# A change to a kernel

A Trainium2 kernel in raw Bass. Each change is traced through the code before it is run; then its result is given, and at the end why.

## The inputs

From the reference program:

~~~python
kernel_name = 'mk_gps_d1_gnn_r8_0c1124'
~~~

The reference program's inputs, by name, type and shape:

~~~text
x: float32 [2500, 512]
src: int32 [80000]
dst: int32 [80000]
L0_gnn_W_e: float32 [8, 512, 64]
L0_gnn_W_r: float32 [8, 512, 64]
L0_gnn_a: float32 [8, 320]
L0_mix_W_in: float32 [512, 512]
L0_mix_b_in: float32 [512]
L0_mix_Wq: float32 [64, 32]
L0_mix_Wk: float32 [64, 32]
L0_mix_Wv: float32 [64, 64]
L0_mix_W_out: float32 [512, 512]
L0_mix_b_out: float32 [512]
L0_ffn_gate_w: float32 [8, 512]
L0_ffn_w1: float32 [8, 256, 512]
L0_ffn_w2: float32 [8, 512, 256]
L0_ffn_w3: float32 [8, 256, 512]
L0_ffn_sw1: float32 [256, 512]
L0_ffn_sw2: float32 [512, 256]
~~~

## The kernel

This version passes the check below. Parts that the changes do not touch are left out, as marked.

~~~python
import concourse.bass as bass
from concourse import mybir
from contextlib import ExitStack
F32 = mybir.dt.float32
BF16 = mybir.dt.bfloat16
I32 = mybir.dt.int32
ALU = mybir.AluOpType
ACT = mybir.ActivationFunctionType
AX = mybir.AxisListType
N, E, F, HEADS, D = 2500, 80000, 512, 8, 64
SLICE, EXPERTS, INNER = 32, 8, 256
P = 128
L = 125
NB = N // L
KF = F // P
GROUP = 2
GE = GROUP * P
CHUNKS = P // HEADS
STRIP = P // KF
MAX_GROUPS = (E + NB * (GE - 1)) // GE
PIECE_GROUPS = -(-MAX_GROUPS // CHUNKS)
GROUPS = PIECE_GROUPS * CHUNKS
ST = GROUPS * GROUP
EP = ST * P
PIECE = EP // CHUNKS
PT = PIECE // P
ROW_BITS = P.bit_length() - 1
ROW_SETS = -(-E // (P * P))
SORT_BITS = ROW_BITS * 2 + (ROW_SETS - 1).bit_length()
LANE_AFTER = [m % 2 for m in range(SORT_BITS - ROW_BITS)]
EDGE_COLS = E // P
V_SETS = 3
V_ROWS = GROUPS // V_SETS
# ... lines 34 to 40 stand in the diff
R = D // KF
PARTS = 3
PART_LOADS = 4
EW = F + HEADS
RECS = 4
RESIDUAL_STORES = 5
BIG = 1e38
# ... lines 48 to 50 left out
    def link(ins):
        count[0] += 1
        ins.then_inc(sem, 1)
        eng.wait_ge(sem, base + count[0])
    link.count = count
# ... lines 56 to 75 left out
def in_turns(eng, turns, steps, bufs):
    last = max(behind for behind, _ in steps)
# ... lines 78 to 99 left out
def clear_semaphores(nc, sems):
    with nc.Block() as block:
        @block.gpsimd
        def _(pool):
# ... lines 104 to 110 stand in the diff
            return ctx.enter_context(nc.sbuf_tensor(name, shape, dt))
        def ps(name, shape):
            return ctx.enter_context(nc.psum_tensor(name, shape, F32))
        sems = []
# ... lines 115 to 118 left out
        def of_space(size, dt=F32):
            taken[0] += size
            part = space[:, taken[0] - size:taken[0]]
# ... lines 122 to 129 left out
        src_i, dst_i = early[:, 0:EDGE_COLS].bitcast(I32), early[:, EDGE_COLS:2 * EDGE_COLS].bitcast(I32)
# ... lines 131 to 136 left out
        spread = early[0:V_ROWS, 0:2 * GROUPS].rearrange("p (i c v) -> p i c v", i=2, c=V_SETS)
        merged_i = early[0:V_ROWS, 0:V_SETS * GE].bitcast(I32).rearrange("p (c x) -> p c x", c=V_SETS)
        key_i, source_i = (early[:, V_SETS * GE + h * ST:V_SETS * GE + (h + 1) * ST].bitcast(I32) for h in range(2))
        source = early[:, V_SETS * GE + 2 * ST:V_SETS * GE + 3 * ST]
        ids_begin = V_SETS * GE + 3 * ST
        local_b = early[0:V_ROWS, ids_begin:ids_begin + V_SETS * GE // 2].bitcast(BF16).rearrange("p (c x) -> p c x", c=V_SETS)
        row_of = of_space(ST).rearrange("p (v j) -> p v j", j=GROUP)
        row_parts = [of_space(PARTS * EW // 2)[0:L, :].bitcast(BF16).rearrange("p (s c) -> p s c", s=PARTS) for h in range(2)]
        late = sb("sort_rows", [P, KF * F])
        by_row = [late[:, h * WIDE:(h + 1) * WIDE].rearrange("p (a x) -> p a x", x=P) for h in range(2)]
        upper = late[:, 2 * WIDE:2 * WIDE + WIDE // 2].rearrange("p (a x) -> p a x", x=P // 2)
        block_row = late[:, 5 * WIDE // 2:5 * WIDE // 2 + GROUPS]
        source_of = late[0:V_ROWS, 0:V_SETS * GE].bitcast(I32).rearrange("p (c x) -> p c x", c=V_SETS)
        w_out = late[:, :].rearrange("p (k f) -> p k f", k=KF)
        final = by_row[0]
        w_v = sb("w_v", [P, KF, F])
        qt_all, kt_all = sb("qt_all", [P, 2, N]), sb("kt_all", [P, 2, N])
        flat_q, flat_k = (one[:, :, :].rearrange("p g n -> p (g n)") for one in (qt_all, kt_all))
        w_in_t = flat_q[:, 0:KF * F].rearrange("p (c f) -> p c f", c=KF)
        w_in = flat_k[:, 0:KF * F].rearrange("p (k f) -> p k f", k=KF)
# ... lines 157 to 172 left out
        head_row_i, head_row = sb("head_row_i", [P, 1], I32), sb("head_row", [P, 1])
# ... lines 174 to 177 left out
        parity_i, parity = sb("parity_i", [P, 1], I32), sb("parity", [P, 1])
# ... lines 179 to 184 left out
        v_iota, row_iota = sb("v_iota", [P, V_SETS]), sb("row_iota", [P, ROW_SETS])
        passed, moved = sb("passed", [P, V_SETS, NB - 1]), sb("moved", [P, V_SETS, NB - 1])
        block_of, group_of, beyond = sb("block_of", [P, V_SETS]), sb("group_of", [P, V_SETS]), sb("beyond", [P, V_SETS])
        ends = sb("list_ends", [1, 2], I32)
# ... lines 189 to 191 left out
        iotas_ready, consts_ready, ends_set, edges_in, zeroed = (sem(n) for n in ("iotas_ready", "consts_ready", "ends_set", "edges_in", "zeroed"))
        w_in_in, mix_in, w_r_in, w_e_in, a_in, w_out_in = (sem(n) for n in ("w_in_in", "mix_in", "w_r_in", "w_e_in", "a_in", "w_out_in"))
# ... lines 194 to 200 left out
        pick_set, keys_picked, map_done, merged_out = (sem(n) for n in ("pick_set", "keys_picked", "map_done", "merged_out"))
# ... lines 202 to 211 left out
        block = block_ctx.enter_context(nc.Block())
# ... lines 213 to 222 left out
        @block.sync
        def _(sp):
            sp.dma_start(src_i, a["src"].rearrange("(p t) -> p t", t=EDGE_COLS)).then_inc(edges_in, 16)
            sp.dma_start(dst_i, a["dst"].rearrange("(p t) -> p t", t=EDGE_COLS)).then_inc(edges_in, 16)
            x_rows = a["x"].rearrange("(t p) f -> p t f", p=L)
            for i in range(X_PARTS):
# ... lines 229 to 236 stand in the diff
                sp.wait_ge(u_set, t + 1)
                sp.dma_start(tab_v[cols(t), :], row_v[t % 2][0:L, :]).then_inc(rows_out[t % 2], 16)
# ... lines 239 to 245 stand in the diff
                sp.wait_ge(rows_out[h], 48 * (NB // 2))
            sp.wait_ge(qk_done, NB)
            sp.wait_ge(merged_out, 64)
            per = NB // PART_LOADS
            for i in range(PART_LOADS):
                sp.dma_start(parts[:, i * per:(i + 1) * per, :, :].rearrange("p b s c -> p b (s c)"),
                             tab_parts[i * per * L:(i + 1) * per * L, :].rearrange("(b p) c -> p b c", p=L)).then_inc(parts_in, 16)
            sp.wait_ge(parts_in, 16 * PART_LOADS)
        @block.gpsimd
        def _(pool):
            g_ = nc.gpsimd
            g_.memset(wqk2[:, :], 0.0)
            g_.memset(wv2[:, :], 0.0).then_inc(zeroed, 1)
            g_.iota(row[:, :], pattern=[[1, P]], base=0, channel_multiplier=0, allow_small_or_imprecise_dtypes=True).then_inc(iotas_ready, 1)
            g_.iota(col[:, :], pattern=[[1, 1]], base=0, channel_multiplier=1, allow_small_or_imprecise_dtypes=True).then_inc(iotas_ready, 1)
            g_.memset(ones[:, :], 1.0).then_inc(consts_ready, 1)
            g_.memset(eps[:, :], 1e-5)
            g_.iota(parity_i[:, :], pattern=[[1, 1]], base=0, channel_multiplier=1).then_inc(iotas_ready, 1)
            g_.iota(row_iota[:, :], pattern=[[P, ROW_SETS]], base=0, channel_multiplier=1, allow_small_or_imprecise_dtypes=True).then_inc(iotas_ready, 1)
            g_.iota(v_iota[:, :], pattern=[[V_ROWS, V_SETS]], base=0, channel_multiplier=1, allow_small_or_imprecise_dtypes=True).then_inc(iotas_ready, 1)
# ... lines 266 to 272 stand in the diff
            g_.tensor_scalar(half_prd, a_row[:, :, 4, :], 0.5, None, ALU.mult).then_inc(square_link, 1)
            pool.wait_ge(fold_kept, 2)
            pool.wait_ge(w_e_in, 16 * KF)
            g_.tensor_tensor(product[0], w_e, a_part(0), ALU.mult).then_inc(product_set, 1)
            g_.tensor_tensor(product[1], w_e, a_part(1), ALU.mult).then_inc(product_set, 1)
            pool.wait_ge(w_r_in, 16 * KF)
            pool.wait_ge(term_set, 1)
            g_.tensor_tensor(product[0], w_r, a_part(2), ALU.mult).then_inc(product_set, 1)
# ... lines 281 to 283 left out
            def square(t):
# ... lines 285 to 288 left out
                g_.tensor_tensor(in_place_order(squares[0:L, t % 2, :]), h_r, h_r, ALU.mult).then_inc(square_link, 1)
                pool.wait_ge(square_link, t + 2)
                flat = squares[0:L, t % 2, :].rearrange("p (h d) -> p h d", h=HEADS)
                g_.tensor_tensor(flat, flat, half_prd[0:L, :, :], ALU.mult).then_inc(squares_set, 1)
            def subtract(t, part):
                if part == 0:
# ... lines 295 to 297 left out
                    g_.tensor_tensor(rest[0:L, t % 2, :], row_v[t % 2][0:L, 0:F], row_parts[t % 2][:, 0, 0:F], ALU.subtract).then_inc(rest1_set, 1)
                else:
                    pool.wait_ge(part1_set, t + 1)
                    g_.tensor_tensor(rest[0:L, t % 2, :], rest[0:L, t % 2, :], row_parts[t % 2][:, 1, 0:F], ALU.subtract).then_inc(rest2_set, 1)
            for t in range(NB):
                square(t)
                subtract(t, 0)
                if t >= 1:
                    subtract(t - 1, 1)
            subtract(NB - 1, 1)
        @block.vector
        def _(dve):
# ... lines 310 to 317 left out
            rows = [late[:, h * WIDE:(h + 1) * WIDE] for h in range(2)]
            v.memset(rows[0][:, EDGE_COLS:WIDE], float(PAD_RECORD))
# ... lines 320 to 324 left out
            v.tensor_scalar(limit[:, :], row[:, 1:NB + 1], float(L * KEY), None, ALU.mult)
            v.tensor_scalar(first_head[:, :], row[0:1, :], float(SLICE), None, ALU.is_lt)
            v.tensor_scalar(head_row_i[:, :], head_row_i[:, :], D.bit_length() - 1, None, ALU.logical_shift_right)
# ... lines 328 to 333 left out
            v.tensor_tensor(of_even[:, :], ones[:, :], of_odd[:, :], ALU.subtract)
            dve.wait_ge(edges_in, 32)
            link(v.scalar_tensor_tensor(rows[0][:, 0:EDGE_COLS], src_i, float(KEY), dst_i, ALU.mult, ALU.add))
# ... lines 337 to 392 left out
            def table():
# ... lines 394 to 396 left out
                link(v.tensor_tensor(count[:, :], head_count[:, :], tail_count[:, 0:NB], ALU.subtract))
# ... lines 398 to 437 left out
            def normalize(t, done):
                v.tensor_scalar(xn[t % 2][:, :], x_sb[:, t, :], moments[:, t, 0:1], rstd[:, t:t + 1], ALU.subtract, ALU.mult).then_inc(done, 1)
            def shift_q(t):
# ... lines 441 to 444 left out
                v.tensor_tensor(q_exp[:, :, :], q, q_max[:, :].unsqueeze(2).broadcast_to([L, HEADS, SLICE]), ALU.subtract).then_inc(q_shifted, 1)
# ... lines 446 to 532 left out
            for t in range(NB):
                dve.wait_ge(mix_done, t + 1)
                v.tensor_tensor(x_sb[:, t, :], (ps_xt, ps_qk, ps_sq)[t % 3][0:L, :], x_sb[:, t, :], ALU.add).then_inc(mix_added, 1)
        @block.tensor
        def _(pe):
# ... lines 538 to 562 left out
            def turn_lanes(m):
                at, sets = m % 2 * ROW_BITS % 2, sets_of(m)
# ... lines 565 to 595 left out
            def spread_table():
                pe.wait_ge(spread_set, 1)
                t_.matmul(ps_mirror[:, 0:GROUPS], ones[0:V_ROWS, :], spread[:, 0, :, :].rearrange("p c v -> p (c v)"), start=True, stop=True)
                t_.matmul(ps_plain[:, 512:512 + GROUPS], ones[0:V_ROWS, :], spread[:, 1, :, :].rearrange("p c v -> p (c v)"), start=True, stop=True).then_inc(spread_done, 1)
# ... lines 600 to 727 left out
        def _(act):
# ... lines 729 to 755 left out
            def reverse_rows(m):
                sets, at = sets_of(m), m % 2 * ROW_BITS % 2
                first = ROW_SETS - 1 if last_merge(m) else 0
                act.wait_ge(rows_sorted, m + 1)
                sc.copy(backward[:, first:sets, :], by_row[at][:, first:sets, ::-1]).then_inc(rows_reversed, 1)
# ... lines 761 to 856 left out
            act.wait_ge(kvw_done, 1)
            act.wait_ge(rows_out[0], 48 * (NB // 2))
            act.wait_ge(rows_out[1], 48 * (NB // 2))
            sc.copy(kvw[:, 0, :], ps_hr[:, :])
# ... lines 861 to 867 stand in the diff
    TURNS = GROUPS // TURN
    assert TURNS * TURN == GROUPS and GROUP == 2 and ID_GROUPS * ID_SETS == TURN
    HALF = EW // 2
    with ExitStack() as ctx:
        def sb(name, shape, dt=F32):
            return ctx.enter_context(nc.sbuf_tensor(name, shape, dt))
        def ps(name, shape, dt=F32):
            return ctx.enter_context(nc.psum_tensor(name, shape, dt))
        def sem(name):
            return ctx.enter_context(nc.semaphore(name))
# ... lines 878 to 880 left out
        ids = [sb(f"edge_ids{s}", [L, ID_GROUPS * GE], BF16) for s in range(ID_SETS)]
        onehot_t = sbs("source_onehot_t", [L, GROUP, P], BF16)
        w, w_abs = rows, sbs("w_abs", [P, KF, GE])
        z = sbs("z", [P, KF, GE])
        score = sbs("score", [P, GE])
        a_abs, prd, minus_prd = sb("a_abs", [P, KF]), sb("prd", [P, KF]), sb("minus_prd", [P, KF])
        tiny, corner = sb("tiny", [P, KF]), sb("corner", [P, KF])
        head_i, head_f = sb("head_i", [P, 1], I32), sb("head_f", [P, 1])
        head_sum, head_weight = sb("head_sum", [P, STRIP]), sb("head_weight", [P, KF, STRIP])
        ps_w = ps("ps_w", [P, KF, GE])
# ... lines 891 to 901 left out
        block = ctx.enter_context(nc.Block())
        @block.sync
        def _(sp):
            for tile, part in ((a_abs, 3), (prd, 4)):
                for h in range(HEADS):
                    sp.dma_start(tile[h * R:(h + 1) * R, :], a["L0_gnn_a"][h, part * D:(part + 1) * D].rearrange("(c r) -> r c", r=R),
# ... lines 908 to 917 stand in the diff
                    sp.wait_ge(score_kept, t * BUFS + (h + 1))
                    for c in range(KF):
                        sp.dma_start(scores[c * HEADS:(c + 1) * HEADS, DS((BUFS * t + h) * GE, GE)],
                                     score[h][c * STRIP:c * STRIP + HEADS, :]).then_inc(score_out[h], 16)
                for h in range(BUFS):
                    sp.wait_ge(score_out[h], t * (16 * KF) + 16 * KF)
                    sp.sem_inc(score_free, 1)
        @block.gpsimd
        def _(pool):
            nc.gpsimd.iota(head_i[:, :], pattern=[[1, 1]], base=0, channel_multiplier=1).then_inc(iota_set, 1)
            for n in range(GROUPS):
                q = n % RING
                if n >= RING:
                    pool.wait_ge(summed, n - RING + 1)
                for j in range(GROUP):
                    tile = n * GROUP + j
                    nc.gpsimd.indirect_dma_start(rows[q][:, j, :], None, tab_v,
                                                 bass.IndirectOffsetOnAxis(ap=edge["dst"][:, tile:tile + 1], axis=0)).then_inc(gathered[q], 16)
        @block.vector
        def _(dve):
# ... lines 938 to 940 left out
            link(v.tensor_scalar(head_i[:, :], head_i[:, :], R.bit_length() - 1, None, ALU.logical_shift_right))
# ... lines 942 to 956 left out
            def locate(n, q, turn):
                at_least(dve, ids_in[q // ID_GROUPS], turn * 16 + 16)
                at_least(dve, expanded, (n - BUFS + 1) * GROUP)
                x = q % ID_GROUPS * GE
                v.tensor_scalar(onehot_t[q % BUFS][:, :, :].rearrange("p j e -> p (j e)"), ids[q // ID_GROUPS][:, x:x + GE], col[0:L, 0:1], None, ALU.is_equal).then_inc(located, 1)
            def differ(n, q, turn, j):
# ... lines 963 to 965 left out
                v.tensor_tensor(w[q % RING][:, j, :].rearrange("p (a b) -> p a b", a=2), rows[q % RING][:, j, :].rearrange("p (a b) -> p a b", a=2),
                                ps_u[j][:, :, 0:HALF], ALU.subtract).then_inc(differed, 1)
# ... lines 968 to 971 left out
            def multiply(n, q, turn):
# ... lines 973 to 975 left out
                for c in range(KF):
                    ins = v.scalar_tensor_tensor(z[h][:, c, :], w_abs[h][:, c, :], corner[:, c:c + 1], w_abs[h][:, c, :], ALU.subtract, ALU.mult)
                ins.then_inc(z_set, 1)
            in_turns(v, TURNS, ((2, differ_first), (2, differ_second), (4, multiply), (0, locate)), TURN)
        @block.tensor
        def _(pe):
            pe.wait_ge(vectors_set, 1)
            pe.wait_ge(parts_in, 16 * PART_LOADS)
            block_of = {}
            def expand(n, q, j, b):
                at_least(pe, located, n + 1)
                at_least(pe, differed, n * GROUP + j - 1)
                for half in range(2):
                    for part in range(PARTS):
                        rows_of_part = parts[:, DS(b, 1), part, half * HALF:(half + 1) * HALF].rearrange("p o c -> p (o c)")
                        ins = nc.tensor.matmul(ps_u[j][:, half, 0:HALF], onehot_t[q % BUFS][:, j, :], rows_of_part, start=part == 0, stop=part == PARTS - 1)
                ins.then_inc(expanded, 1)
            def expand_first(n, q, turn):
                block_of[q] = pe.value_load(group_block[0:1, DS(n, 1)], min_val=0, max_val=NB - 1)
# ... lines 995 to 1004 left out
            def add_heads(n, q, turn):
# ... lines 1006 to 1008 left out
                for c in range(KF):
                    strip = ps_heads[q % 2][c * STRIP:(c + 1) * STRIP, 0:GE]
# ... lines 1011 to 1016 left out
        @block.scalar
        def _(act):
            sc = nc.scalar
            def fetch_ids(n, q, turn):
                if q % ID_GROUPS == 0:
                    at_least(act, located, n - TURN + ID_GROUPS)
                    act.dma_start(ids[q // ID_GROUPS][:, :], local_ids[DS(n, ID_GROUPS), :].rearrange("g x -> (g x)").partition_broadcast(L)).then_inc(ids_in[q // ID_GROUPS], 16)
            def magnitudes(n, q, turn):
                h = q % BUFS
                at_least(act, turned, n + 1)
                at_least(act, z_set, n - BUFS + 1)
                sc.activation(w_abs[h][:, :, :], ps_w[:, :, :], ACT.Abs).then_inc(abs_set, 1)
            def keep_scores(n, q, turn):
                at_least(act, summed, n + 1)
# ... lines 1031 to 1047 stand in the diff
        carries, carry_p = sb("carries", [HEADS, CHUNKS, 2]), sb("carry_p", [P, 2])
        BATCH = 4
        batches = [(i, min(BATCH, PT - i)) for i in range(0, PT, BATCH)]
        STRETCH = 4 * BATCH
        stretches = [(i * P, min(i + STRETCH, PT) * P) for i in range(0, PT, STRETCH)]
        ps_t = [ctx.enter_context(nc.psum_tensor(f"ps_weight_t{h}", [P, BATCH, P], F32)) for h in range(2)]
        scores_in = [sem(f"scores_in{k}") for k in range(KF)]
        link_s, ends_set, ends_out, pieces_in = sem("softmax_link"), sem("ends_set"), sem("ends_out"), sem("pieces_in")
        carries_set, carries_out, carry_in = sem("carries_set"), sem("carries_out"), sem("carry_in")
        shifted, exped = sem("shifted"), sem("exped")
        turned, kept = [sem(f"weights_turned{h}") for h in range(2)], [sem(f"weights_kept{h}") for h in range(2)]
        block = ctx.enter_context(nc.Block())
        @block.sync
        def _(sp):
            for k, part in enumerate(score_parts):
                sp.dma_start(part, scores[k * HEADS:(k + 1) * HEADS, :].rearrange("h (c x) -> (h c) x", c=CHUNKS)).then_inc(scores_in[k], 16)
            sp.wait_ge(ends_set, 1)
            sp.dma_start(carry[0:P, :], ends[:, :]).then_inc(ends_out, 16)
            sp.wait_ge(ends_out, 16)
            sp.dma_start(pieces[:, :, :], carry[0:P, :].rearrange("(h c) k -> h c k", c=CHUNKS)).then_inc(pieces_in, 16)
            sp.wait_ge(carries_set, 1)
# ... lines 1069 to 1081 stand in the diff
            v.tensor_tensor_scan(in_first, reset[:, 0:PIECE], floor, 0.0, ALU.add, ALU.max)
            link(v.tensor_tensor_scan(in_last[:, ::-1], reset[:, 1:PIECE + 1][:, ::-1], floor, 0.0, ALU.add, ALU.max))
            v.tensor_copy(ends[:, 2:3], in_first[:, PIECE - 1:PIECE])
            v.tensor_copy(ends[:, 3:4], in_last[:, 0:1])
            for k in range(1, KF):
                dve.wait_ge(scores_in[0], 16)
# ... lines 1088 to 1113 stand in the diff
                act.wait_ge(shifted, n + 1)
                nc.scalar.activation(alpha[:, begin:end], alpha[:, begin:end], ACT.Exp).then_inc(exped, 1)
                for b, (i, size) in enumerate(batches):
                    if begin <= i * P < end:
                        act.wait_ge(turned[b % 2], b // 2 + 1)
                        for x in range(size):
                            ins = nc.scalar.copy(weights[:, :, i + x, :], ps_t[b % 2][:, x, :].rearrange("p (h c) -> p c h", h=HEADS))
                        ins.then_inc(kept[b % 2], 1)
        @block.tensor
        def _(pe):
            for b, (i, size) in enumerate(batches):
                pe.wait_ge(exped, i // STRETCH + 1)
                if b >= 2:
                    pe.wait_ge(kept[b % 2], b // 2)
                for x in range(size):
                    ins = nc.tensor.transpose(ps_t[b % 2][:, x, :], alpha[:, (i + x) * P:(i + x + 1) * P], const["ident"][:, :])
                ins.then_inc(turned[b % 2], 1)
def gather_messages(nc, const, edge, group_block, weights, tab_e, sums, denominators):
    row = const["row"]
# ... lines 1133 to 1135 left out
    with ExitStack() as ctx:
        def sb(name, shape, dt=F32):
            return ctx.enter_context(nc.sbuf_tensor(name, shape, dt))
        def sem(name):
            return ctx.enter_context(nc.semaphore(name))
# ... lines 1141 to 1153 left out
        tile_weights = weights.rearrange("p c i h -> p (c i) h")
        block = ctx.enter_context(nc.Block())
        @block.gpsimd
        def _(pool):
            for n in range(GROUPS):
                q = n % RING
                if n >= RING:
                    pool.wait_ge(messages_set, n - RING + 1)
                for j in range(GROUP):
                    tile = n * GROUP + j
                    nc.gpsimd.indirect_dma_start(rows[q][:, j, :], None, tab_e,
                                                 bass.IndirectOffsetOnAxis(ap=edge["dst"][:, tile:tile + 1], axis=0)).then_inc(gathered[q], 16)
        @block.vector
        def _(dve):
# ... lines 1168 to 1173 left out
            def weigh(n, q, turn):
# ... lines 1175 to 1177 left out
                v.tensor_tensor(onehot[h][:, :, :], node_row[q // RING].unsqueeze(1).broadcast_to([P, GROUP, L]),
                                edge["local"][:, DS(n * GROUP, GROUP)].unsqueeze(2).broadcast_to([P, GROUP, L]), ALU.is_equal)
# ... lines 1180 to 1184 left out
            def add_up(n, q, turn):
                b = dve.value_load(group_block[0:1, DS(n, 1)], min_val=0, max_val=NB - 1)
                at_least(dve, summed, n + 1)
                at_least(dve, added, n)
                total = sums[:, DS(b, 1), :].rearrange("p o f -> p (o f)")
                v.tensor_tensor(total, ps_sum[q % BUFS][:, :], total, ALU.add)
                den = denominators[:, DS(b, 1), :].rearrange("p o h -> p (o h)")
                v.tensor_tensor(den, ps_den[q % BUFS][:, 0:HEADS], den, ALU.add).then_inc(added, 1)
            in_turns(v, TURNS, ((0, weigh), (2, add_up)), TURN)
        @block.tensor
        def _(pe):
            def add_edges(n, q, turn):
                h = q % BUFS
                at_least(pe, messages_set, n + 1)
                at_least(pe, added, n - BUFS + 1)
                for j in range(GROUP):
                    nc.tensor.matmul(ps_sum[h][:, :], onehot[h][:, j, :], messages[h][:, j, :], start=j == 0, stop=j == GROUP - 1)
                    ins = nc.tensor.matmul(ps_den[h][:, 0:HEADS], onehot[h][:, j, :],
                                           tile_weights[:, DS(n * GROUP + j, 1), :].rearrange("p o h -> p (o h)"),
                                           start=j == 0, stop=j == GROUP - 1)
                ins.then_inc(summed, 1)
            in_turns(nc.tensor, TURNS, ((0, add_edges),), TURN)
        @block.scalar
        def _(act):
            act.wait_ge(rows_laid, 1)
            def lay_weights(n, q, turn):
                if q % RING == 0:
                    at_least(act, messages_set, n - RING)
                    nc.scalar.copy(laid[q // RING], tile_weights[:, DS(n * GROUP, RING * GROUP), :].rearrange("p j h -> p (j h)")).then_inc(weights_laid, 1)
            in_turns(nc.scalar, TURNS, ((0, lay_weights),), TURN)
def route_and_share(nc, a, const, ffn, x_sb, sums, denominators, spare, raw_space, idle, tokens, tab_x, tab_r, residual_out, lists):
    ident, tri, ones, row, eps = (const[k] for k in ("ident", "tri", "ones", "row", "eps"))
    IH = INNER // P
    CHUNK = 4
# ... lines 1219 to 1228 left out
    with ExitStack() as ctx:
        def sb(name, shape, dt=F32):
            return ctx.enter_context(nc.sbuf_tensor(name, shape, dt))
        def ps(name, shape):
            return ctx.enter_context(nc.psum_tensor(name, shape, F32))
        def sem(name):
            return ctx.enter_context(nc.semaphore(name))
# ... lines 1236 to 1274 left out
        block = ctx.enter_context(nc.Block())
# ... lines 1276 to 1281 left out
        def _(sp):
            sp.dma_start(gate_rows, a["L0_ffn_gate_w"]).then_inc(s["gate_in"], 16)
            def load(m):
                name, e = MATRICES[m]
                if m >= RAWS:
                    sp.wait_ge(weights_turned, m - RAWS + 1)
                whole = a[name][e, :, :] if name in ("L0_ffn_w1", "L0_ffn_w2", "L0_ffn_w3") else a[name]
                rows = raw[m % RAWS].rearrange("p (k i) -> p k i", k=KF) if wide(m) else raw[m % RAWS].rearrange("p (i f) -> p i f", f=F)
                sp.dma_start(rows, whole.rearrange("(k p) f -> p k f", p=P)).then_inc(loaded[m % RAWS], 16)
            for m in range(RAWS):
                load(m)
            sp.wait_ge(s["filled"], 1)
            for one in lists:
                sp.dma_start(one.rearrange("(p c) o -> p (c o)", c=TOKEN_TILES), fill[:, :]).then_inc(s["fill_out"], 16)
            for m in range(RAWS, len(MATRICES)):
                load(m)
            per = NB // RESIDUAL_STORES
            for i in range(RESIDUAL_STORES):
                sp.wait_ge(s["y_added"], (i + 1) * per)
                sp.dma_start(tab_r[i * per * L:(i + 1) * per * L, :].rearrange("(t p) f -> p t f", p=L), x_sb[:, i * per:(i + 1) * per, :]).then_inc(residual_out, 16)
        @block.gpsimd
        def _(pool):
            nc.gpsimd.memset(fill[:, :], PAD_RECORD).then_inc(s["filled"], 1)
            nc.gpsimd.iota(ids[:, :], pattern=[[L, NB]], base=0, channel_multiplier=1)
            nc.gpsimd.iota(tile_iota[:, :], pattern=[[1, TOKEN_TILES]], base=0, channel_multiplier=0, allow_small_or_imprecise_dtypes=True).then_inc(s["iotas"], 1)
            pool.wait_ge(s["iotas"], 1)
            for n in range(NB):
                pool.wait_ge(s["staged_set"], n + 1)
                nc.gpsimd.dma_start(tab_x[n * L:(n + 1) * L, :], staged[n % STAGED]).then_inc(xn2_out[n % STAGED], 16)
            for q in range(STAGED):
                pool.wait_ge(xn2_out[q], 16 * (NB // STAGED))
            pool.wait_ge(s["fill_out"], 16 * RECS)
            pool.wait_ge(s["slots_set"], 1)
            for t in range(NB):
                j = t % RECS
                if t >= RECS:
                    pool.wait_ge(written[j], 16 * (t // RECS))
                nc.gpsimd.indirect_dma_start(lists[j], bass.IndirectOffsetOnAxis(ap=tokens["slot"][:, t:t + 1], axis=0),
                                             ids[:, t:t + 1], None).then_inc(written[j], 16)
            for j, one in enumerate(lists):
                pool.wait_ge(written[j], 16 * (NB // RECS))
                nc.gpsimd.dma_start(listed[:, j, :], one.rearrange("(c p) o -> c (p o)", p=P)).then_inc(s["listed_in"], 16)
        @block.vector
        def _(dve):
# ... lines 1326 to 1332 left out
            def share_out(c):
                at, heads = slice(c * CHUNK, (c + 1) * CHUNK), slice(c * CHUNK * HEADS, (c + 1) * CHUNK * HEADS)
                by_head = sums[:, at, :].rearrange("p b (h d) -> p (b h) d", d=D)
                link(v.tensor_tensor(by_head, by_head, inverse[:, heads].unsqueeze(2).broadcast_to([L, CHUNK * HEADS, D]), ALU.mult))
            def add_up(c):
                at = slice(c * CHUNK, (c + 1) * CHUNK)
# ... lines 1339 to 1346 left out
            def normalize(c):
# ... lines 1348 to 1351 left out
                for t in tiles(c):
# ... lines 1353 to 1355 left out
                    v.tensor_scalar(staged[t % STAGED], x_sb[:, t, :], moments[:, t, 0:1], rstd[:, t:t + 1], ALU.subtract, ALU.mult).then_inc(s["staged_set"], 1)
# ... lines 1357 to 1380 left out
            v.tensor_tensor(ahead[:, :, :], running[:, :, :], routed[:, :, :], ALU.subtract).then_inc(s["prefix_set"], 1)
# ... lines 1382 to 1398 left out
            for t in range(NB):
                dve.wait_ge(s["y_done"], t + 1)
                v.tensor_tensor(x_sb[:, t, :], ps_y[t % 2][0:L, :], x_sb[:, t, :], ALU.add).then_inc(s["y_added"], 1)
# ... lines 1402 to 1410 left out
        def _(pe):
            t_ = nc.tensor
            def turn_matrix(m):
# ... lines 1414 to 1416 left out
                for half in range(IH):
                    for k in range(KF):
                        at = k * INNER + half * P if wide(m) else half * F + k * P
# ... lines 1420 to 1482 left out
        def _(act):
            sc = nc.scalar
            def keep_matrix(m):
# ... lines 1486 to 1489 left out
                for half in range(IH):
# ... lines 1491 to 1498 left out
                    else:
                        at = (name == "L0_ffn_w3") * INNER + half * P
                        ins = sc.copy(ffn["up"][:, :, e, at:at + P], columns)
                ins.then_inc(weights_kept, 1)
            def deviate(c):
                act.wait_ge(s["var"], c + 1)
                at = slice(c * CHUNK, (c + 1) * CHUNK)
                sc.activation(deviation[:, at], moments[:, at, 1], ACT.Sqrt, bias=eps[0:L, 0:1]).then_inc(s["dev"], 1)
# ... lines 1507 to 1553 left out
def run_experts(nc, const, ffn, tokens, tab_x, tab_r, residual_out, out):
    ident = const["ident"]
    LAST = TOKEN_TILES - 1
    with ExitStack() as ctx:
        def sb(name, shape, dt=F32):
            return ctx.enter_context(nc.sbuf_tensor(name, shape, dt))
        def ps(name):
            return ctx.enter_context(nc.psum_tensor(name, [P, F], F32))
        def sem(name):
            return ctx.enter_context(nc.semaphore(name))
# ... lines 1564 to 1569 left out
        block = ctx.enter_context(nc.Block())
        @block.gpsimd
        def _(pool):
            for t in range(TOKEN_TILES + 3):
                if t < TOKEN_TILES:
                    pool.wait_ge(s["turned"], t + 1)
                    nc.gpsimd.indirect_dma_start(rows[:, :], None, tab_x, bass.IndirectOffsetOnAxis(ap=tokens["id"][:, t:t + 1], axis=0)).then_inc(s["gathered"], 16)
                if t == 2:
                    pool.wait_ge(residual_out, 16 * RESIDUAL_STORES)
                if t >= 3:
                    pool.wait_ge(s["y_set"], t - 1)
                if 2 <= t <= TOKEN_TILES + 1:
                    nc.gpsimd.indirect_dma_start(residual[:, :], None, tab_r, bass.IndirectOffsetOnAxis(ap=tokens["id"][:, t - 2:t - 1], axis=0)).then_inc(s["residual_in"], 16)
                if t >= 3:
                    nc.gpsimd.indirect_dma_start(out, bass.IndirectOffsetOnAxis(ap=tokens["place"][:, t - 3:t - 2], axis=0), y[:, :], None,
                                                 bounds_check=N - 1, oob_is_err=False).then_inc(s["y_out"], 16)
            pool.wait_ge(s["y_out"], 16 * TOKEN_TILES)
        @block.vector
        def _(dve):
            v = nc.vector
            for n in ("turned", "h_turned", "hidden_set", "y_set"):
                dve.sem_inc(s[n], 1)
            def activate(t):
                dve.wait_ge(s["tanh_set"], t + 1)
                v.scalar_tensor_tensor(gate[:, :], gate[:, :], 1.0, ps_up[:, 0:INNER], ALU.add, ALU.mult).then_inc(s["gated"], 1)
                dve.wait_ge(s["gated"], t + 1)
                dve.wait_ge(s["h_turned"], t + 1)
                v.tensor_tensor(hidden[:, :], ps_up[:, INNER:2 * INNER], gate[:, :], ALU.mult).then_inc(s["hidden_set"], 1)
            def add_residual(t):
                dve.wait_ge(s["y_done"], t + 2)
                dve.wait_ge(s["residual_in"], t * 16 + 16)
                if not isinstance(t, int) or t > 0:
                    dve.wait_ge(s["y_out"], t * 16)
                v.tensor_tensor(y[:, :], ps_y[:, :], residual[:, :], ALU.add).then_inc(s["y_set"], 1)
            activate(0)
            activate(1)
            add_residual(0)
            with v.Fori(2, TOKEN_TILES) as t:
                activate(t)
                add_residual(t - 1)
            add_residual(LAST)
        @block.tensor
        def _(pe):
# ... lines 1613 to 1654 left out
        @block.scalar
        def _(act):
# ... lines 1657 to 1677 left out
                keep_x(t + 1)
                keep_hidden(t)
            tanh(LAST)
            keep_hidden(LAST)
# ... lines 1682 to 1688 stand in the diff
    tab_x, tab_r = dram("token_rows_in", [N, F]), dram("residual_rows", [N, F])
    token_lists = [dram(f"token_list{j}", [TOK_ROWS, 1], I32) for j in range(RECS)]
    scores, carry = dram("scores", [KF * HEADS, EP]), dram("carry", [2 * P, 4])
    with ExitStack() as ctx:
        def sb(name, shape, dt=F32):
            return ctx.enter_context(nc.sbuf_tensor(name, shape, dt))
        def sem(name):
            return ctx.enter_context(nc.semaphore(name))
        const = make_constants(nc, sb)
        edge = {"dst": sb("edge_dst", [P, ST], I32), "local": sb("edge_local", [P, ST])}
        group_block = sb("group_block", [1, GROUPS], I32)
        x_sb = sb("x_sb", [L, NB, F])
        assert NB * PARTS * EW <= 2 * (NB * F + CHUNKS * PT * HEADS)
# ... lines 1702 to 1716 stand in the diff
        idle = [edge["local"][:, :], edge["dst"][:, :].bitcast(F32)]
        tokens = {"slot": sb("token_slot", [L, NB], I32), "expert": sb("token_expert", [1, TOKEN_TILES], I32), "id": sb("token_id", [P, TOKEN_TILES], I32),
                  "place": sb("token_place", [P, TOKEN_TILES], I32)}
        residual_out = sem("residual_out")
        route_and_share(nc, a, const, ffn, x_sb, sums, denominators, sums_space[:, EXPERTS * INNER // P * F:NB * F], weights_space, idle, tokens, tab_x, tab_r, residual_out, token_lists)
        run_experts(nc, const, ffn, tokens, tab_x, tab_r, residual_out, out)
# ... lines 1723 to 1740 left out
~~~

## The check

Each version is built for the chip and then run in the instruction-level simulator with its race detector on. The run must end, and the outputs must be finite and agree with the reference within bounds. A version can fail by a data race, a semaphore race, a deadlock, NaN or inf, wrong values, a read of memory that it has not written, or a refusal by the build. The simulator fills memory that was never written with NaN and refuses most reads of bytes that still belong to an earlier tile. The race detector takes semaphore waits and drains, with what follows from them, as order. Queue order serves between TensorE's matmuls and transposes, except in the row-tile case below; on another engine it does not order a compute instruction's write after an earlier compute instruction's read, whatever the distance. It also counts as data races, when nothing orders them, two engines on one PSUM bank and 32-partition quadrant, reads included; two matmuls from different row tiles of one tiling mode into one bank and quadrant; and two Pool instructions in which different Q7 cores both read or both write the same 16 partitions, the cores being counted from each operand's start partition. A wait on an engine's compute instruction covers its earlier compute instructions. Most reads of SBUF or PSUM bytes last written under another tensor's name are refused, padding included.

## Change 1, to the kernel above

~~~diff
--- before.py
+++ after.py
@@ -34,7 +34,8 @@
 assert EDGE_COLS * P == E and V_ROWS * V_SETS == GROUPS and ROW_SETS == 5
 assert ROW_SETS * P * P >= E + GE
 KEY = 4096
-PAD_RECORD = (KEY - 1) * KEY
+PAD_SOURCE = KEY - 1
+PAD_RECORD = PAD_SOURCE * KEY
 ROUND = 12582912.0
 TOKEN_TILES = (N + EXPERTS * (P - 1)) // P
 TOK_ROWS = TOKEN_TILES * P
@@ -104,7 +105,7 @@
             first, last = sems[0].num, sems[-1].num
             assert [one.num for one in sems] == list(range(first, last + 1))
             pool.sem_clear(range(first, last + 1))
-def sort_and_project(nc, a, const, edge, group_block, merged, x_sb, space, tab_v, tab_e, tab_parts, parts, parts_in, local_ids):
+def sort_and_project(nc, a, const, edge, group_block, sources, x_sb, space, tab_v, tab_e, tab_parts, parts, parts_in, local_ids):
     ident, ones, eps, row, rowb, identb, tri, col = (const[k] for k in ("ident", "ones", "eps", "row", "rowb", "identb", "tri", "col"))
     with ExitStack() as ctx:
         def sb(name, shape, dt=F32):
@@ -229,8 +230,8 @@
                 at = slice(i * TILES_A_PART, (i + 1) * TILES_A_PART)
                 sp.dma_start(x_sb[:, at, :], x_rows[:, at, :]).then_inc(x_in[i], 16)
             sp.wait_ge(ends_set, 1)
-            sp.dma_start(merged[0:1, :], ends[:, 0:1]).then_inc(merged_out, 16)
-            sp.dma_start(merged[EP + 1:EP + 2, :], ends[:, 1:2]).then_inc(merged_out, 16)
+            sp.dma_start(sources[0:1, :], ends[:, 0:1]).then_inc(merged_out, 16)
+            sp.dma_start(sources[EP + 1:EP + 2, :], ends[:, 1:2]).then_inc(merged_out, 16)
             for t in range(NB):
                 sp.wait_ge(he_kept, t + 1)
                 sp.dma_start(tab_e[cols(t), :], row_e[0:L, t % 2, :]).then_inc(rows_out[t % 2], 16)
@@ -239,7 +240,7 @@
                 sp.wait_ge(part2_set, t + 1)
                 sp.dma_start(tab_parts[cols(t), :], row_parts[t % 2].rearrange("p s c -> p (s c)")).then_inc(rows_out[t % 2], 16)
             sp.wait_ge(map_done, 1)
-            sp.dma_start(merged[1:1 + EP, :].rearrange("(c v x) o -> v c (x o)", c=V_SETS, v=V_ROWS), merged_i[:, :, :]).then_inc(merged_out, 16)
+            sp.dma_start(sources[1:1 + EP, :].rearrange("(c v x) o -> v c (x o)", c=V_SETS, v=V_ROWS), source_of[:, :, :]).then_inc(merged_out, 16)
             sp.dma_start(local_ids.rearrange("(c v) x -> v c x", c=V_SETS), local_b[:, :, :]).then_inc(merged_out, 16)
             sp.dma_start(w_out, a["L0_mix_W_out"].rearrange("(k p) f -> p k f", p=P)).then_inc(w_out_in, 16)
             for h in range(2):
@@ -266,7 +267,7 @@
             g_.iota(head_row_i[:, :], pattern=[[1, 1]], base=0, channel_multiplier=1).then_inc(iotas_ready, 1)
             g_.iota(head_col[:, :, :], pattern=[[-2, 2], [1, P // SLICE], [0, SLICE]], base=0, channel_multiplier=0,
                     allow_small_or_imprecise_dtypes=True).then_inc(iotas_ready, 1)
-            g_.memset(ends[:, :], PAD_RECORD).then_inc(ends_set, 1)
+            g_.memset(ends[:, :], PAD_SOURCE).then_inc(ends_set, 1)
             def a_part(i):
                 return a_row[:, :, i, :].unsqueeze(1).broadcast_to([P, KF, HEADS, D])
             pool.wait_ge(a_in, 16)
@@ -861,7 +862,7 @@
             sc.copy(kvw[:, 1, :], ps_he[:, :]).then_inc(kvw_kept, 1)
         block_ctx.close()
         clear_semaphores(nc, sems)
-def score_edges(nc, a, const, edge, group_block, tab_v, parts, parts_in, scores, merged, keys, keys_in, local_ids):
+def score_edges(nc, a, const, edge, group_block, tab_v, parts, parts_in, scores, sources, keys, keys_in, local_ids):
     ident, row, col = const["ident"], const["row"], const["col"]
     BUFS, RING, TURN = 3, 6, 12
     ID_GROUPS, ID_SETS = 3, 4
@@ -908,10 +909,10 @@
                                  allow_slow_non_contiguous=True).then_inc(vectors_in, 16)
             for h in range(HEADS):
                 rows_of_head = slice(h * CHUNKS, (h + 1) * CHUNKS)
-                sp.dma_start(keys[rows_of_head, 1:PIECE + 1], merged[1:1 + EP, :].rearrange("(c x) o -> c (x o)", c=CHUNKS)).then_inc(keys_in, 16)
-                sp.dma_start(keys[rows_of_head, 0:1], merged[0:EP, :].rearrange("(c x) o -> c (x o)", c=CHUNKS)[:, 0:1],
+                sp.dma_start(keys[rows_of_head, 1:PIECE + 1], sources[1:1 + EP, :].rearrange("(c x) o -> c (x o)", c=CHUNKS)).then_inc(keys_in, 16)
+                sp.dma_start(keys[rows_of_head, 0:1], sources[0:EP, :].rearrange("(c x) o -> c (x o)", c=CHUNKS)[:, 0:1],
                              allow_slow_non_contiguous=True).then_inc(keys_in, 16)
-                sp.dma_start(keys[rows_of_head, PIECE + 1:PIECE + 2], merged[2:2 + EP, :].rearrange("(c x) o -> c (x o)", c=CHUNKS)[:, PIECE - 1:PIECE],
+                sp.dma_start(keys[rows_of_head, PIECE + 1:PIECE + 2], sources[2:2 + EP, :].rearrange("(c x) o -> c (x o)", c=CHUNKS)[:, PIECE - 1:PIECE],
                              allow_slow_non_contiguous=True).then_inc(keys_in, 16)
             with nc.sync.Fori(0, GROUPS // BUFS) as t:
                 for h in range(BUFS):
@@ -1031,17 +1032,18 @@
                 at_least(act, score_free, n - BUFS + 1)
                 sc.copy(score[q % BUFS][:, :], ps_heads[q % 2][:, 0:GE]).then_inc(score_kept, 1)
             in_turns(sc, TURNS, ((9, magnitudes), (0, fetch_ids), (11, keep_scores)), TURN)
-def softmax_weights(nc, const, scores, keys, keys_in, carry, weights, from_left, sums, denominators):
+def softmax_weights(nc, const, scores, keys, keys_in, carry, weights, sums_space, denominators):
     with ExitStack() as ctx:
         def sb(name, shape, dt=F32):
             return ctx.enter_context(nc.sbuf_tensor(name, shape, dt))
         def sem(name):
             return ctx.enter_context(nc.semaphore(name))
         reset = sb("reset", [P, PIECE + 1])
-        alpha, from_right, in_last = sb("alpha", [P, PIECE]), sb("from_right", [P, PIECE]), sb("in_last", [P, PIECE], BF16)
+        alpha, highest, in_last = sb("alpha", [P, PIECE]), sb("highest", [P, PIECE]), sb("in_last", [P, PIECE], BF16)
         in_first = keys[:, 0:PIECE].bitcast(F32)
+        from_left = sums_space[:, 0:PIECE]
         lowest = sb("lowest", [P, 1])
-        score_parts = (alpha[:, :], from_right[:, :], from_left, weights.rearrange("p c i h -> p (c i h)"))
+        score_parts = (alpha[:, :], highest[:, :], from_left, weights.rearrange("p c i h -> p (c i h)"))
         ends = sb("ends", [P, 4])
         pieces = sb("pieces", [HEADS, CHUNKS, 4])
         state = sb("state", [HEADS, CHUNKS, 2])
@@ -1069,13 +1071,18 @@
             sp.dma_start(carry[P:2 * P, 0:2].rearrange("(h c) k -> h c k", c=CHUNKS), carries[:, :, :]).then_inc(carries_out, 16)
             sp.wait_ge(carries_out, 16)
             sp.dma_start(carry_p[:, :], carry[P:2 * P, 0:2]).then_inc(carry_in, 16)
+        @block.gpsimd
+        def _(pool):
+            nc.gpsimd.memset(denominators[:, :, :], 0.0)
+            nc.gpsimd.memset(sums_space[:, PIECE:NB * F], 0.0)
+            pool.wait_ge(ends_set, 1)
+            nc.gpsimd.memset(sums_space[:, 0:PIECE], 0.0)
         @block.vector
         def _(dve):
             v = nc.vector
             link = linker(dve, link_s)
             dve.wait_ge(keys_in, 16 * 3 * HEADS)
             v.memset(lowest[:, :], -BIG)
-            link(v.tensor_scalar(keys[:, :], keys[:, :], KEY.bit_length() - 1, None, ALU.logical_shift_right))
             link(v.tensor_tensor(reset[:, :], keys[:, 1:PIECE + 2], keys[:, 0:PIECE + 1], ALU.not_equal))
             link(v.tensor_scalar(reset[:, :], reset[:, :], -BIG, None, ALU.mult))
             floor = lowest[:, 0:1].broadcast_to([P, PIECE])
@@ -1088,26 +1095,23 @@
                 dve.wait_ge(scores_in[k], 16)
                 link(v.tensor_tensor(score_parts[0], score_parts[0], score_parts[k], ALU.add))
             link(v.scalar_tensor_tensor(alpha[:, :], alpha[:, :], 0.2, alpha[:, :], ALU.mult, ALU.max))
-            v.tensor_tensor_scan(from_left[:, :], reset[:, 0:PIECE], alpha[:, :], -BIG, ALU.add, ALU.max)
-            link(v.tensor_tensor_scan(from_right[:, ::-1], reset[:, 1:PIECE + 1][:, ::-1], alpha[:, ::-1], -BIG, ALU.add, ALU.max))
+            link(v.tensor_tensor_scan(from_left[:, :], reset[:, 0:PIECE], alpha[:, :], -BIG, ALU.add, ALU.max))
+            link(v.tensor_tensor_scan(highest[:, ::-1], reset[:, 1:PIECE + 1][:, ::-1], from_left[:, ::-1], -BIG, ALU.add, ALU.max))
             v.tensor_copy(ends[:, 0:1], from_left[:, PIECE - 1:PIECE])
-            link(v.tensor_copy(ends[:, 1:2], from_right[:, 0:1]))
+            link(v.tensor_copy(ends[:, 1:2], highest[:, 0:1]))
             dve.sem_inc(ends_set, 1)
-            link(v.tensor_tensor(from_right[:, :], from_left[:, :], from_right[:, :], ALU.max))
             dve.wait_ge(pieces_in, 16)
             v.tensor_tensor_scan(state[:, :, 0], pieces[:, :, 2], pieces[:, :, 0], -BIG, ALU.add, ALU.max)
             v.tensor_tensor_scan(state[:, ::-1, 1], pieces[:, ::-1, 3], pieces[:, ::-1, 1], -BIG, ALU.add, ALU.max)
             link(v.memset(carries[:, :, :], -BIG))
             v.tensor_copy(carries[:, 1:CHUNKS, 0], state[:, 0:CHUNKS - 1, 0])
             v.tensor_copy(carries[:, 0:CHUNKS - 1, 1], state[:, 1:CHUNKS, 1]).then_inc(carries_set, 1)
-            v.memset(denominators[:, :, :], 0.0)
             dve.wait_ge(carry_in, 16)
             for begin, end in stretches:
                 at = slice(begin, end)
-                link(v.scalar_tensor_tensor(from_right[:, at], in_first[:, at], carry_p[:, 0:1], from_right[:, at], ALU.add, ALU.max))
-                link(v.scalar_tensor_tensor(from_right[:, at], in_last[:, at], carry_p[:, 1:2], from_right[:, at], ALU.add, ALU.max))
-                v.tensor_tensor(alpha[:, at], alpha[:, at], from_right[:, at], ALU.subtract).then_inc(shifted, 1)
-            v.memset(sums[:, :, :], 0.0)
+                link(v.scalar_tensor_tensor(highest[:, at], in_first[:, at], carry_p[:, 0:1], highest[:, at], ALU.add, ALU.max))
+                link(v.scalar_tensor_tensor(highest[:, at], in_last[:, at], carry_p[:, 1:2], highest[:, at], ALU.add, ALU.max))
+                v.tensor_tensor(alpha[:, at], alpha[:, at], highest[:, at], ALU.subtract).then_inc(shifted, 1)
         @block.scalar
         def _(act):
             for n, (begin, end) in enumerate(stretches):
@@ -1682,7 +1686,7 @@
 def program(nc, a, out):
     def dram(name, shape, dt=F32):
         return nc.dram_tensor(name, shape, dt, kind="Internal").ap()
-    merged = dram("sorted_records", [EP + 2, 1], I32)
+    sources = dram("sorted_sources", [EP + 2, 1], I32)
     local_ids = dram("local_ids", [GROUPS, GE], BF16)
     tab_v, tab_e = dram("target_rows", [N, EW]), dram("message_rows", [N, F])
     tab_parts = dram("source_parts", [N, PARTS * EW], BF16)
@@ -1702,15 +1706,15 @@
         edge_space, denominators = sb("edge_space", [P, NB * F + CHUNKS * PT * HEADS]), sb("denominators", [L, NB, HEADS])
         parts = edge_space[0:L, 0:NB * PARTS * EW // 2].bitcast(BF16).rearrange("p (b s c) -> p b s c", b=NB, s=PARTS)
         parts_in = sem("parts_in")
-        sort_and_project(nc, a, const, edge, group_block, merged, x_sb, edge_space[:, :], tab_v, tab_e, tab_parts, parts, parts_in, local_ids)
+        sort_and_project(nc, a, const, edge, group_block, sources, x_sb, edge_space[:, :], tab_v, tab_e, tab_parts, parts, parts_in, local_ids)
         sums_space = edge_space[:, 0:NB * F]
         weights_space = edge_space[:, NB * F:NB * F + CHUNKS * PT * HEADS]
         weights = weights_space.rearrange("p (c i h) -> p c i h", c=CHUNKS, h=HEADS)
         sums = sums_space[0:L, :].rearrange("p (b f) -> p b f", b=NB)
         keys_in = sem("keys_in")
         with nc.sbuf_tensor("keys", [P, PIECE + 2], I32) as keys:
-            score_edges(nc, a, const, edge, group_block, tab_v, parts, parts_in, scores, merged, keys, keys_in, local_ids)
-            softmax_weights(nc, const, scores, keys, keys_in, carry, weights, sums_space[:, 0:PIECE], sums, denominators)
+            score_edges(nc, a, const, edge, group_block, tab_v, parts, parts_in, scores, sources, keys, keys_in, local_ids)
+            softmax_weights(nc, const, scores, keys, keys_in, carry, weights, sums_space, denominators)
         gather_messages(nc, const, edge, group_block, weights, tab_e, sums, denominators)
         ffn = {"up": sb("up_t", [P, KF, EXPERTS, 2 * INNER]), "down": sums_space[:, 0:EXPERTS * INNER // P * F].rearrange("p (e i f) -> p e i f", e=EXPERTS, f=F),
                "gate_up": sb("gate_up_t", [P, KF, EXPERTS + INNER]), "shared_down": sb("shared_down_t", [P, INNER // P, F])}
~~~

### Trace

1. Hunks in order.
- Constants: `PAD_SOURCE = KEY - 1` = 4095 is added; `PAD_RECORD` keeps its value.
- `sort_and_project` takes `sources` in place of `merged`.
- The two end cells, 0 and EP+1, are stored to `sources` from `ends`.
- The body store of `1:1 + EP` now reads `source_of` in place of `merged_i`; its semaphore is still `merged_out`.
- The `ends` memset takes `PAD_SOURCE`.
- `score_edges` loads `keys` from `sources`, with the same three slices per head.
- `softmax_weights` takes `sums_space`; `from_right` becomes `highest`, and `from_left` is cut inside the function.
- A Pool block is added with three memsets, one of them behind `ends_set`.
- The DVE loses the key shift, the merging maximum and the two memsets; the reverse scan now reads `from_left`.
- `program` renames the DRAM tensor and passes `sums_space`.

2. Numbers. L = 125, NB = 20, GE = 256. MAX_GROUPS = (80000 + 20*255)//256 = 332, PIECE_GROUPS = 21, GROUPS = 336, ST = 672, EP = 86016, PIECE = 5376. V_ROWS = 112, V_SETS = 3. NB*F = 10240 and KF*F = 2048.

3. Values in `ends`. The old pad, 4095*4096, became 4095 after the shift by 12. The new pad is 4095 directly, so the cells before the first edge and after the last hold the same number once the shift is gone. `ends` is I32, and 4095 is exact. The `ends_set` increment stays on the memset, and `sp.wait_ge(ends_set, 1)` precedes both stores.

4. Values in `source_of`. It is declared as `late[0:V_ROWS, 0:V_SETS * GE].bitcast(I32)`, shape [112, 3, 256], the same shape as `merged_i`, so the DRAM rearrangement still matches: 3*112*256 = 86016 = EP. The lines that write `source_of`, and the instruction that raises `map_done`, are left out. The name suggests the record shifted right by 12, but that is not shown.

5. Where does the moved read lie? `merged_i` is cut from `early`; `source_of` is cut from `late`, partitions 0 to 111, columns 0 to 767. What else touches `late` after `map_done`? The declaration `w_out = late[:, :].rearrange("p (k f) -> p k f", k=KF)` covers all 128 partitions and all 2048 columns. So `w_out` contains every byte of `source_of`.

6. The SP queue around the store, contiguous in the diff:
`sp.wait_ge(map_done, 1)`
`sp.dma_start(sources[1:1 + EP, :]..., source_of[:, :, :]).then_inc(merged_out, 16)`
`sp.dma_start(local_ids..., local_b[:, :, :]).then_inc(merged_out, 16)`
`sp.dma_start(w_out, a["L0_mix_W_out"]...).then_inc(w_out_in, 16)`
The first DMA reads `late[0:112, 0:768]`; the third writes `late[0:128, 0:2048]`. Could a wait stand between them? None is printed, and the hunk shows the lines adjacent. The earliest printed wait on `merged_out` is `sp.wait_ge(merged_out, 64)`, after the w_out load has been issued, after both `rows_out` waits and after `qk_done`. It cannot hold back that load.

7. Does the queue order the two DMAs? The Trainium skill, in its DMA page, says that nothing orders DMAs across the 16 engines, and that the ordering available is a wait on the first DMA's full completion semaphore before the second is issued. On a single engine and queue it says only that an earlier descriptor has finished reading by the time a later one completes. Here the store has 112 rows and the load 128, each divisible by 16, so both spread over all 16 engines, with 7 and 8 rows a share. Row 7 of the store, for example, belongs to a different share from row 7 of the load, so even that weaker fact does not cover the pair.
The check takes semaphore waits and drains as order, and outside TensorE does not let queue order place a compute instruction's write after an earlier compute instruction's read. The `source_of` read and the `w_out` write are therefore unordered.

8. Was the old arrangement free of this? `merged_i` and `local_b` both lie in `early`, which `w_out` does not alias, and `map_done` covered the compute-engine accesses to `late`. The old SP sequence needed no wait at that spot; the moved source creates the need. `local_b` remains harmless for the w_out load.

9. The remaining places. Key loads: `score_edges` reads `sources` after the SP wait for `merged_out` at 64, which is four DMAs of 16: two ends, the body and `local_ids`. The count is unchanged.

10. Removed shift in softmax. `reset` compares neighbouring `keys` with `not_equal`; the cells hold sources in place of records, so the shift has no other job. `keys` is written by 24 DMAs, and the DVE waits for 16*3*8 first. The value question closes, given step 4.

11. Scans. `from_left` is linked before the reverse scan, which the new read-after-write needs. At index i the reverse scan takes the maximum of `from_left[i..]` within the segment. The segment's last element in the piece already holds that piece's segment maximum, so `highest[i]` equals the old maximum of the left and right scans. `highest[:, 0:1]` is the first segment's maximum, the same as the old `from_right[0]`. The lowest sum is near -2e38, which is finite. The separate maximum is redundant.

12. Pool memsets. `sums_space[:, 5376:10240]` is disjoint from `from_left`, columns 0 to 5375, and from `weights`, which starts at 10240. `denominators` is separate. Does the last memset, on columns 0 to 5375, meet readers of `from_left`? Its readers are the score sum, the reverse scan and the copy into `ends[:, 0:1]`, and its writers are the score load and the first scan. All precede the linked copy into `ends[:, 1:2]`, whose wait covers the earlier DVE instructions; `dve.sem_inc(ends_set, 1)` follows that wait. Later DVE lines use only `highest`, `in_first`, `in_last`, `alpha` and the carries. The wait `pool.wait_ge(ends_set, 1)` closes this one.

13. Pool operands all start at partition 0, so each Q7 core keeps its own 16 partitions. The 128-partition memset also covers rows 125 to 127, inside the same tensor. The memsets come after `score_edges`, where `parts` was read; its block lies inside its own `with`.

14. Weighing. The softmax rewrite holds together. The fault is in `sort_and_project`: a DMA read of `late` followed by an unguarded DMA write over the same bytes. No schedule contains an order between them, so the detector should report it whatever the timing, and before any comparison of values could show overwritten source ids. The forecast is a data race between the `source_of` store and the `w_out` load. The main doubt is whether the detector treats same-queue DMAs as ordered for a write after a read.

Verdict before the run: it fails with a data race (chance of passing: 8 in 100).

### Result

The version failed with a data race.

~~~text
RaceCondition: Single-core race (core 0)
WRITE(sort_rows) without proper synchronization with prior op READ(sort_rows) that updates merged_out to 48, but this WRITE only waited on merged_out >= 0. Both are SDMA packets (numbered per (queue, engine) ring, over the whole run, in the order their producers registered them): prior is packets on HWDGE queue of SP (qSPDynamicHW) engines 0,1,2,3,4,5,6,7,8,9,10,11,12,13,14,15 (#68 on engine 0); current is packets on HWDGE queue of SP (qSPDynamicHW) engines 0,1,2,3,4,5,6,7,8,9,10,11,12,13,14,15 (#70 on engine 0): the two DMAs spray these bytes over their engines differently (or the simulator d [cut]
Prior Instruction I-182 :  SP DMACopy wait:S[map_done]>=1 out=[dt.int32@sorted_sources_set+1:[[256, 112], [28672, 3], [1, 256]]] in=[dt.int32@sort_rows_set:[[2048, 112], [256, 3], [1, 256]]] queue=qSPDynamicHW mode=Copy oob_is_err=True cce_op=AluOpType.bypass single_packet=False ant_dge_precooked=True  update:S[merged_out]+=16
Current Instruction I-184 :  SP DMACopy out=[dt.float32@sort_rows_set:[[2048, 128], [512, 4], [1, 512]]] in=[dt.float32@in_L0_mix_W_out_dram_set:[[512, 128], [65536, 4], [1, 512]]] queue=qSPDynamicHW mode=Copy oob_is_err=True cce_op=AluOpType.bypass single_packet=False ant_dge_precooked=True  update:S[w_out_in]+=16
~~~

## Trying a fix

Steps 5 to 7 found this fault: I-182 reads `sort_rows` (`source_of`), and I-184 overwrites it (`w_out`) after waiting only on `merged_out` >= 0. The repair tried here completes the store first. A wait for 64 after the `local_ids` store counts all four increments, so none can substitute for 48.

~~~diff
--- before.py
+++ after.py
@@ -243,4 +243,5 @@
             sp.dma_start(sources[1:1 + EP, :].rearrange("(c v x) o -> v c (x o)", c=V_SETS, v=V_ROWS), source_of[:, :, :]).then_inc(merged_out, 16)
             sp.dma_start(local_ids.rearrange("(c v) x -> v c x", c=V_SETS), local_b[:, :, :]).then_inc(merged_out, 16)
+            sp.wait_ge(merged_out, 64)
             sp.dma_start(w_out, a["L0_mix_W_out"].rearrange("(k p) f -> p k f", p=P)).then_inc(w_out_in, 16)
             for h in range(2):
~~~

The wait reaches 64 only when both end stores, the body store and the `local_ids` store have completed, so the `w_out` write follows the read of `source_of`. All four are issued earlier on SP and need nothing from the load, so no deadlock arises. The later wait for 64 stays true. What remains is a fault hidden behind this one, in the left-out writer of `source_of` or in the new Pool memsets, whose printed order looks sound. Chance of passing: 90 in 100.

The patched version passed the check.

The run confirms that waiting for the stores before the load removes the race and that no further fault shows in the simulator; the patched version was not run on a chip. The patch cures the fault and keeps the whole change. It gives up any overlap of the `w_out` load with the stores, `local_ids` included, though only the body store reads `late`. The later `sp.wait_ge(merged_out, 64)` is now redundant.

## Why change 1 failed

The deciding rule is in the DMA page of the Trainium skill: nothing orders DMAs across the 16 engines, and only the full completion semaphore does. Within one ring a later write does follow an earlier read, but these two DMAs need not put the same bytes on the same ring. Before the change the store read `merged_i`, which the load does not write. By the same page a chip could store wrong source ids too; not run.

The trace in hindsight. Steps 5 to 7 decided it: `w_out` covers `source_of`, no wait stands between, and 112 and 128 rows give shares of 7 and 8 rows. Step 7's example of row 7 is unsupported: it takes shares of consecutive rows for the load, while the DMA page gives engine 1 of a 128-partition transfer partitions 4 to 7 and 36 to 39. The shares still differ somewhere: by that page engine 0 takes eight rows of the load, all below 112, while an equal split of the store gives it only seven. The message offers a different spread as one of two readings, the second of which is cut off.

Step 12 is false in "Later DVE lines use only `highest`, `in_first`, `in_last`, `alpha` and the carries": after `dve.sem_inc(ends_set, 1)` the DVE also reads `pieces` and writes and reads `state`. Neither lies in `sums_space`, so the close stands.

Step 8's claim that `early` does not alias `w_out` rests on a left-out declaration, and its remark on `map_done` rests on left-out code; step 4 marked the unseen writers of `source_of`. The result settles step 14's doubt: being on one SP queue did not order this pair.

To carry over. When a DMA store is pointed at another buffer, check which views alias its new source, and whether every later write of those bytes is ordered after the store's read. A wait on the store's full completion semaphore gives that order; being on the same queue gives it to a later DMA only for bytes that both DMAs put on the same ring.
